# Order of the first-layer matmuls in the first edge group of each later step, on the tensor engine

A Trainium2 kernel in raw Bass, reviewed for correctness before it was run.

## The reference

~~~python
import numpy as np
import jax
import jax.numpy as jnp
def _softmax(x, axis=-1):
    return jax.nn.softmax(x, axis=axis)
def _gelu(x):
    return jax.nn.gelu(x, approximate=True)
def _silu(x):
    return jax.nn.silu(x)
def _sigmoid(x):
    return jax.nn.sigmoid(x)
def _layernorm(x, axis=-1, eps=1e-05):
    m = jnp.mean(x, axis=axis, keepdims=True)
    v = jnp.var(x, axis=axis, keepdims=True)
    return (x - m) / jnp.sqrt(v + eps)
def _scatter_add(tgt, idx, src, axis=0):
    return tgt.at[idx].add(src)
def _segment_sum(src, seg, n):
    return jax.ops.segment_sum(src, seg, n)
kernel_name = 'mk_gnn_resnorm_d1_gnn_r32_07449a'
def setup_inputs(seed: int=0):
    np.random.seed(seed)
    _w = jnp.asarray
    def _rec_inputs():
        import jax
        import jax.numpy as jnp
        _gk = jax.random.key(seed)
        x = -0.0003713 + 1 * jax.random.normal(jax.random.fold_in(_gk, 1), (3125, 128), jnp.float32)
        src = jax.random.randint(jax.random.fold_in(_gk, 2), (50000,), 0, 3125, jnp.int32)
        dst = jnp.minimum((3125 * jax.random.uniform(jax.random.fold_in(_gk, 3), (50000,)) ** 2.0).astype(jnp.int32), 99999)
        _o = jnp.argsort(dst, stable=True)
        src = src[_o]
        dst = dst[_o]
        edge_attr_4 = 0.000669165 + 0.999965 * jax.random.normal(jax.random.fold_in(_gk, 11), (50000, 4), jnp.float32)
        return (x, src, dst, edge_attr_4)
    x, src, dst, edge_attr_4 = _rec_inputs()
    def _L0_gnn_setup():
        import jax, jax.numpy as jnp
        import numpy as np
        N_NODES = 3125
        N_EDGES = 18750
        D = 128
        H = 256
        RAW = 4
        STEPS = 4
        EPS = 1e-05
        def _swish(v):
            return v * jax.nn.sigmoid(v)
        def _layernorm(v, g, b):
            m = jnp.mean(v, axis=-1, keepdims=True)
            var = jnp.var(v, axis=-1, keepdims=True)
            return (v - m) * jax.lax.rsqrt(var + EPS) * g + b
        key = jax.random.key(seed)
        ks = jax.random.split(key, 16)
        def w(k, shape, fan_in):
            return jax.random.normal(k, shape, dtype=jnp.float32) / np.sqrt(fan_in)
        x = jax.random.normal(ks[0], (N_NODES, D), dtype=jnp.float32)
        edge_index = jax.random.randint(ks[1], (2, N_EDGES), 0, N_NODES, dtype=jnp.int32)
        edge_attr_raw = jax.random.normal(ks[2], (N_EDGES, RAW), dtype=jnp.float32)
        return {'x': x, 'edge_index': edge_index, 'edge_attr_raw': edge_attr_raw, 'enc_W': w(ks[3], (RAW, D), RAW), 'enc_b': jnp.zeros((D,), jnp.float32), 'eW1': w(ks[4], (3 * D, H), 3 * D), 'eb1': jnp.zeros((H,), jnp.float32), 'eW2': w(ks[5], (H, D), H), 'eb2': jnp.zeros((D,), jnp.float32), 'eg': jnp.ones((D,), jnp.float32), 'ebeta': jnp.zeros((D,), jnp.float32), 'nW1': w(ks[6], (2 * D, H), 2 * D), 'nb1': jnp.zeros((H,), jnp.float32), 'nW2': w(ks[7], (H, D), H), 'nb2': jnp.zeros((D,), jnp.float32), 'ng': jnp.ones((D,), jnp.float32), 'nbeta': jnp.zeros((D,), jnp.float32)}
    _L0_gnn_all = _L0_gnn_setup()
    _L0_gnn_in = {k: v for k, v in _L0_gnn_all.items() if k in ('enc_W', 'enc_b', 'eW1', 'eb1', 'eW2', 'eb2', 'eg', 'ebeta', 'nW1', 'nb1', 'nW2', 'nb2', 'ng', 'nbeta')}
    del _L0_gnn_all
    return {'x': x, 'src': src, 'dst': dst, 'edge_attr_4': edge_attr_4, 'L0_gnn_enc_W': _L0_gnn_in['enc_W'], 'L0_gnn_enc_b': _L0_gnn_in['enc_b'], 'L0_gnn_eW1': _L0_gnn_in['eW1'], 'L0_gnn_eb1': _L0_gnn_in['eb1'], 'L0_gnn_eW2': _L0_gnn_in['eW2'], 'L0_gnn_eb2': _L0_gnn_in['eb2'], 'L0_gnn_eg': _L0_gnn_in['eg'], 'L0_gnn_ebeta': _L0_gnn_in['ebeta'], 'L0_gnn_nW1': _L0_gnn_in['nW1'], 'L0_gnn_nb1': _L0_gnn_in['nb1'], 'L0_gnn_nW2': _L0_gnn_in['nW2'], 'L0_gnn_nb2': _L0_gnn_in['nb2'], 'L0_gnn_ng': _L0_gnn_in['ng'], 'L0_gnn_nbeta': _L0_gnn_in['nbeta']}
def reference(x, src, dst, edge_attr_4, L0_gnn_enc_W, L0_gnn_enc_b, L0_gnn_eW1, L0_gnn_eb1, L0_gnn_eW2, L0_gnn_eb2, L0_gnn_eg, L0_gnn_ebeta, L0_gnn_nW1, L0_gnn_nb1, L0_gnn_nW2, L0_gnn_nb2, L0_gnn_ng, L0_gnn_nbeta):
    import jax
    import jax.numpy as jnp
    def _L0_gnn_ref(x, edge_index, edge_attr_raw, enc_W, enc_b, eW1, eb1, eW2, eb2, eg, ebeta, nW1, nb1, nW2, nb2, ng, nbeta):
        import jax, jax.numpy as jnp
        import numpy as np
        N_NODES = 3125
        N_EDGES = 18750
        D = 128
        H = 256
        RAW = 4
        STEPS = 4
        EPS = 1e-05
        def _swish(v):
            return v * jax.nn.sigmoid(v)
        def _layernorm(v, g, b):
            m = jnp.mean(v, axis=-1, keepdims=True)
            var = jnp.var(v, axis=-1, keepdims=True)
            return (v - m) * jax.lax.rsqrt(var + EPS) * g + b
        src = edge_index[0]
        dst = edge_index[1]
        edge_attr = _swish(edge_attr_raw @ enc_W + enc_b)
        for _ in range(STEPS):
            e_in = jnp.concatenate([edge_attr, x[src], x[dst]], axis=-1)
            e_upd = _layernorm(_swish(e_in @ eW1 + eb1) @ eW2 + eb2, eg, ebeta)
            edge_attr = edge_attr + e_upd
            agg = jax.ops.segment_sum(edge_attr, dst, num_segments=N_NODES)
            n_in = jnp.concatenate([x, agg], axis=-1)
            x = x + _layernorm(_swish(n_in @ nW1 + nb1) @ nW2 + nb2, ng, nbeta)
        return x
    edge_index = jnp.stack([src, dst])
    x = _layernorm(x + _L0_gnn_ref(x, edge_index, edge_attr_4, L0_gnn_enc_W, L0_gnn_enc_b, L0_gnn_eW1, L0_gnn_eb1, L0_gnn_eW2, L0_gnn_eb2, L0_gnn_eg, L0_gnn_ebeta, L0_gnn_nW1, L0_gnn_nb1, L0_gnn_nW2, L0_gnn_nb2, L0_gnn_ng, L0_gnn_nbeta), axis=-1)
    return x
_drawn_inputs = setup_inputs
def setup_inputs(seed=0):
    import zlib
    import numpy as np
    out = dict(_drawn_inputs(seed))
    spreads = {'L0_gnn_enc_b': (0.0, 0.1),
     'L0_gnn_eb1': (0.0, 0.1),
     'L0_gnn_eb2': (0.0, 0.1),
     'L0_gnn_eg': (1.0, 0.2),
     'L0_gnn_ebeta': (0.0, 0.1),
     'L0_gnn_nb1': (0.0, 0.738),
     'L0_gnn_nb2': (0.0, 0.487),
     'L0_gnn_ng': (1.0, 0.2),
     'L0_gnn_nbeta': (0.0, 0.1)}
    factors = {}
    for name, (base, spread) in spreads.items():
        noise = np.random.default_rng([zlib.crc32(name.encode()), seed]).standard_normal(out[name].shape)
        drawn = base * np.exp(spread * noise) if base else spread * noise
        out[name] = jnp.asarray(drawn.astype(out[name].dtype))
    for name, factor in factors.items():
        out[name] = (out[name] * factor).astype(out[name].dtype)
    return out
~~~

## The kernel before

This version passed the check below.

Parts that the change does not touch are left out, as marked.

~~~python
from contextlib import ExitStack
import concourse.bass as bass
from concourse import mybir
F32, F16, F8, I32 = mybir.dt.float32, mybir.dt.float16, mybir.dt.float8e4, mybir.dt.int32
ALU = mybir.AluOpType
ACT = mybir.ActivationFunctionType
AX = mybir.AxisListType
ds = bass.ds
P = 128
N, E = 3125, 50000
D, H, RAW, STEPS, EPS = 128, 256, 4, 4, 1e-5
TPG = 4
GE = TPG * P
G1 = -(-E // GE)
NT = -(-N // P)
NPAD = NT * P
G2 = (E + NT * (GE - 1)) // GE
G2 += G2 % 2
LAST = E - (G1 - 1) * GE
CH = 5
NCH = NT // CH
CW = CH * P
EP, EC = 125, 400
R = 4
R8 = 8
RE = 8
HOLD = 2
R12 = 12
LAG = 4
KA = 3 * RAW + 2
AW = RAW * E // EP
EVEN = 16
PARTS = ((0, EP // EVEN * EVEN), (EP // EVEN * EVEN, EP))
WHOLE = (G1 - 1) // EVEN * EVEN
EARLY = 4
SHIFTS = (16, 24, 32, 40, 48)
HALF_N = P // 2
HALF_E = GE // 2
SORT = 15616
SCRATCH = SORT + GE * 12
ARENA = SCRATCH + 6400
RSQRT_SEED = float(0x5F3759DF)
ROOT_C0, ROOT_C1, ROOT_C2 = 1.87661616, -1.25213599, 0.37552002
NEWTON_OPS = 9
def build_program(nc, attr_t, x_in, src_in, dst_in, attr_in, enc_W, enc_b, eW1, eb1, eW2, eb2, eg, ebeta,
                  nW1, nb1, nW2, nb2, ng, nbeta, out):
    ctx = ExitStack()
    with ctx:
        def sb(name, shape, dt):
            return ctx.enter_context(nc.sbuf_tensor(name, shape, dt))
        def sem(name):
            return ctx.enter_context(nc.semaphore(name))
        def dram(name, shape, dt):
            return nc.dram_tensor(name, shape, dt, kind="Internal").ap()
# ... lines 55 to 211 left out
        psum = ctx.enter_context(nc.psum_tensor("psum", [P, 8, 512], F32))
        def ps_h(k):
            return psum[:, 2 * k:2 * k + 2, :]
        def ps_v(k):
# ... lines 216 to 228 left out
        SU = Sems("setup")
        GS = Sems("general")
        Z = Sems("init")
        ES = Sems("edge")
        ND = Sems("node")
# ... lines 234 to 297 left out
        NW = 16 * 20
        NX = 16 * (N // P // 4 + 1)
        def general_sp(sp):
# ... lines 301 to 319 left out
            group_sp(sp)
            sp.wait_ge(SU("cols"), 4)
            sp.wait_ge(SU("x"), NX)
            sp.wait_ge(SU("w"), NW)
# ... lines 324 to 421 left out
        def group_dve(dve):
# ... lines 423 to 452 left out
            dve.wait_ge(SU("groupT"), 1)
            dve.tensor_copy(rel_all[:, :, 0:G2], psum[:, 2, :].rearrange("p (t g) -> p t g", t=TPG)[:, :, 0:G2]).then_inc(SU("cols"), 1)
            dve.wait_ge(SU("groupT"), 2)
            dve.tensor_copy(idx_all[:, :, :].rearrange("p g t -> p t g"),
                            psum[:, 3, :].rearrange("p (t g) -> p t g", t=TPG)[:, :, 0:G2]).then_inc(SU("cols"), 1)
            dve.wait_ge(SU("groupT"), 3)
            dve.tensor_copy(win[0:1, 0:G2], psum[0:1, 0, 128:128 + G2]).then_inc(SU("cols"), 1)
            dve.tensor_scalar(half_win[0:1, :, 0:G2], psum[0:1, 0, 2 * P:4 * P].rearrange("a (h g) -> a h g", h=2)[:, :, 0:G2], 2.0, None, ALU.mult).then_inc(SU("cols"), 1)
        def weight_parts(dve):
            chain = SU("weights")
            n = [0]
            def done(i):
                i.then_inc(chain, 1)
                n[0] += 1
                dve.wait_ge(chain, n[0])
            def centre(w, cols):
                done(dve.tensor_reduce(cols, w, AX.X, ALU.add))
                done(dve.tensor_scalar(cols, cols, -1.0 / D, None, ALU.mult))
# ... lines 471 to 495 left out
        W_OPS = 2 + 6 + 4 + 12
# ... lines 497 to 595 left out
        class Groups:
            U = R
            def __init__(self, S, lo, hi):
                self.S, self.lo, self.hi = S, lo, hi
            def loop(self, eng, body, back, ahead):
                U = self.U
# ... lines 602 to 617 left out
        class Init:
# ... lines 619 to 669 left out
            def pe(self, pe):
# ... lines 671 to 702 left out
                def project(t):
# ... lines 704 to 710 left out
                    pe.matmul(psum[:, 7, 0:H], ones16[:, :], p_bias[:, :], start=False, stop=True,
                              skip_group_check=True).then_inc(S("tab_pq"), 1)
                pe.wait_ge(S("one"), R + 2)
                turn(self.lo)
# ... lines 715 to 776 left out
            def dve(self, dve):
                S, here, count, ring = self.S, self.here, self.count, self.ring
                def matrices_of(g):
# ... lines 780 to 785 left out
                    dve.tensor_tensor(oh0[k].rearrange("p (t n) -> p t n", t=TPG),
                                      node_iota[:, :].unsqueeze(1).to_broadcast([P, TPG, P]),
                                      rel_all[:, :, g:g + 1].to_broadcast([P, TPG, P]), ALU.is_equal, saturate=False).then_inc(S("oh"), 1)
                    dve.wait_ge(S(f"rb{k}"), ring(g))
                    dve.tensor_scalar(oht0[k], rel_b[k], part_cmp[:, :], None, ALU.is_equal, saturate=False).then_inc(S("oht"), 1)
                def add_counts(g):
                    if g not in here:
# ... lines 793 to 826 left out
        class Edge(Groups):
            U = R8
# ... lines 829 to 842 left out
            def rows_sem(self, off):
                return self.S(f"rows{off % R}" if self.lo == 0 else f"extra_rows{off % R}")
            def newton_base(self, s, i, off):
                return (s * (self.per_step // 2) + i * (self.U // 2) + off // 2) * NEWTON_OPS
            def sp(self, sp, s):
                S = self.S
                c = lambda g: s * self.per_step + g + 1
                here = range(self.lo, self.hi)
                def load(g):
# ... lines 852 to 862 left out
                    for part in range(2):
                        sp.dma_start(q_win[k][:, part * H:(part + 1) * H],
                                     q_table[ds(w, P), part * H:(part + 1) * H]).then_inc(S(f"q{k}"), 16)
                def load_sum(g):
# ... lines 867 to 872 left out
                def store(g):
                    if g not in here or s == STEPS - 1:
                        return
                    k = g % R
# ... lines 877 to 888 left out
            def pool(self, pool, s):
                S = self.S
# ... lines 891 to 901 left out
            def pe_parts(self, pe, s):
                S, U = self.S, self.U
                c = lambda i, off: s * self.per_step + U * i + off + 1
                def turn(i, off):
# ... lines 906 to 909 left out
                    if self.has(i, off - 1):
                        pe.wait_ge(S("eT"), c(i, off - 1))
                    for p in range(2):
                        for t in range(TPG):
# ... lines 914 to 916 left out
                def hidden(i, off):
# ... lines 918 to 923 left out
                    fence(pe)
                    for half in range(2):
                        for p in range(2):
                            pe.matmul(ps_h(k2)[:, half, :], q_win[k][:, p * H + half * D:p * H + half * D + D], oht[k],
                                      start=p == 0, stop=False, skip_group_check=True)
                    pe.wait_ge(*self.gathered_dyn(s, i, off))
                    for t in range(TPG):
                        for half in range(2):
                            for p in range(2):
                                x = pe.matmul(ps_h(k2)[:, half, t * P:(t + 1) * P],
                                              rows[k][:, t, p * H + half * D:p * H + half * D + D], ident16[:, :],
                                              start=False, stop=False, skip_group_check=True)
                    x.then_inc(S("src"), 1)
                    pe.wait_ge(S("eT"), c(i, off))
                    for half in range(2):
                        cols = slice(half * D, (half + 1) * D)
                        for w, p in ((w1_hi, 0), (w1_hi, 1), (w1_lo, 0)):
                            x = pe.matmul(ps_h(k2)[:, half, :], w[:, cols], eT[k2][:, p, :],
                                          start=False, stop=w is w1_lo, skip_group_check=True)
                    x.then_inc(S("h"), 1)
                def output(i, off):
# ... lines 945 to 947 left out
                    if self.has(i, off - 2):
                        pe.wait_ge(S("gu"), c(i, off - 2))
                    pe.matmul(ps_v(k2), ones16[:, :], v_bias[:, :], start=True, stop=False, skip_group_check=True)
                    pe.wait_ge(S("hl"), c(i, off))
                    for t in range(TPG):
                        for half in range(2):
                            for h, w in ((hh, w2_hi), (hh, w2_lo), (hl, w2_hi)):
                                x = pe.matmul(ps_v(k2)[:, t * P:(t + 1) * P], h[k2][:, half, t * P:(t + 1) * P], w[:, half, :],
                                              start=False, stop=half == 1 and h is hl, skip_group_check=True)
                    x.then_inc(S("v"), 1)
                def node_sums(i, off):
# ... lines 959 to 966 left out
                    for t in range(TPG):
                        for p in range(2):
                            x = pe.matmul(ps_a[:, 0:P], st_out[k][:, p, t * P:(t + 1) * P], oh[k][:, t * P:(t + 1) * P],
                                          start=t == 0 and p == 0, stop=t == TPG - 1 and p == 1, skip_group_check=True)
                    x.then_inc(S("sum"), 1)
                return turn, hidden, output, node_sums
# ... lines 973 to 984 left out
            def act_parts(self, act, s):
                S, U = self.S, self.U
                c = lambda i, off: s * self.per_step + U * i + off + 1
                def silu(i, off):
# ... lines 989 to 992 left out
                    if self.has(i, off - 2):
                        act.wait_ge(S("v"), c(i, off - 2))
                    act.activation(hh[k2], ps_h(k2), ACT.Silu).then_inc(S("hh"), 1)
                    act.activation(ps_h(k2), ps_h(k2), ACT.Silu).then_inc(S("h32"), 1)
                def squares(i, off):
                    if not self.has(i, off):
# ... lines 999 to 1001 left out
                    if self.has(i, off - 2):
                        act.wait_ge(S("sq"), c(i, off - 2))
                    if off % 2 == 0 and self.has(i, off - 4):
                        act.wait_ge(S("newton"), self.newton_base(s, i, off - 4) + NEWTON_OPS)
                    for t in range(TPG):
# ... lines 1007 to 1010 left out
                def turned(i, off):
# ... lines 1012 to 1015 left out
                    if self.has(i, off - 2):
                        act.wait_ge(S("h"), c(i, off - 2))
                    act.copy(eT[k2], ps_t[:, :].rearrange("c (k e) -> c k e", k=2)).then_inc(S("eT"), 1)
                def high(i, off):
                    if not self.has(i, off):
# ... lines 1021 to 1041 left out
            def dve_slots(self, dve, s):
                S, U = self.S, self.U
                c = lambda i, off: s * self.per_step + U * i + off + 1
                def low(i, off):
# ... lines 1046 to 1050 left out
                    if self.has(i, off - 2):
                        dve.wait_ge(S("v"), c(i, off - 2))
                    dve.scalar_tensor_tensor(hl[k2], ps_h(k2), 1.0, hh[k2], ALU.mult, ALU.subtract).then_inc(S("hl"), 1)
                def gains(i, off):
                    if not self.has(i, off):
# ... lines 1056 to 1109 left out
                def slot(i, j):
                    w = window(i, j - LAG - 3)
                    low(i, j)
                    if j % 2:
# ... lines 1114 to 1124 left out
                        gains(i, j - 1)
                    else:
                        add_window(i, j - LAG - 3, w)
                        low_new(i, j - LAG - 2)
# ... lines 1129 to 1139 left out
        class Fast:
# ... lines 1141 to 1148 left out
            def loaded(self, n):
                return self.S(f"st{n % RE}"), 16 * (self.ring(n, RE) - self.before(n % RE, RE))
            def before(self, k, r):
                return len(range(k, G1, r))
# ... lines 1153 to 1163 left out
            def begin_sp(self, sp):
# ... lines 1165 to 1172 left out
                for k in range(R):
                    sp.wait_ge(Z(f"tab{k}"), 16 * len(range(k, NT, R)))
                sp.wait_ge(SU("cols"), 4)
            def encoded(self, n):
                return ps_v(n % 2) if n >= 2 else psum[:, 7, :]
            def encodes(self, pe):
                def encode(n):
# ... lines 1180 to 1188 left out
                    pe.matmul(self.encoded(n), enc14[:, :], at14[n % R][0:KA, :],
                              start=True, stop=True, skip_group_check=True).then_inc(Z("encm"), 1)
                return encode
            def begin_pe(self, pe):
# ... lines 1193 to 1201 left out
                def project(t):
# ... lines 1203 to 1205 left out
                    pe.matmul(psum[:, t % R, :], xT_all[:, t * P:(t + 1) * P], w_pq[:, :, :].rearrange("p k h -> p (k h)"),
                              start=True, stop=False, skip_group_check=True)
                    pe.matmul(psum[:, t % R, 0:H], ones16[:, :], p_bias[:, :], start=False, stop=True,
                              skip_group_check=True).then_inc(Z("tab_pq"), 1)
                encode = self.encodes(pe)
                pe.wait_ge(SU("xcopy"), 1)
# ... lines 1212 to 1214 left out
                pe.wait_ge(SU("p_bias"), 1)
                pe.wait_ge(SU("cols"), 4)
                for t in range(NT):
                    project(t)
# ... lines 1219 to 1222 left out
            def encode_acts(self, act):
# ... lines 1224 to 1230 left out
                def high(n):
                    if n >= G1:
                        return
                    act.wait_ge(Z("enc"), n + 1)
                    if n >= RE:
                        act.wait_ge(self.S("turned"), n - RE + 1)
                    act.copy(turned_in[n % RE][:, 0, :], e0f[n % 2]).then_inc(Z("hi"), 1)
                return silu, high
            def begin_act(self, act):
# ... lines 1240 to 1261 left out
            def first_matrices(self, dve):
                def matrices_of(n):
# ... lines 1264 to 1269 left out
                    dve.wait_ge(Z(f"rb{k}"), 16 * self.ring(n))
                    dve.tensor_scalar(oht[n % R12], rel_w[k], part_cmp[:, :], None, ALU.is_equal, saturate=False).then_inc(Z("oht"), 1)
                    dve.tensor_tensor(oh[n % R12].rearrange("p (t n) -> p t n", t=TPG),
                                      node_iota[:, :].unsqueeze(1).to_broadcast([P, TPG, P]),
                                      rel_all[:, :, n:n + 1].to_broadcast([P, TPG, P]), ALU.is_equal, saturate=False).then_inc(Z("oh"), 1)
                def low(n):
                    if n >= G1:
                        return
                    dve.wait_ge(Z("hi"), n + 1)
                    dve.scalar_tensor_tensor(turned_in[n % RE][:, 1, :], e0f[n % 2], 1.0, turned_in[n % RE][:, 0, :],
                                             ALU.mult, ALU.subtract).then_inc(Z("lo"), 1)
                return matrices_of, low
# ... lines 1282 to 1302 left out
            def sp(self, sp, s, node):
                S = self.S
# ... lines 1305 to 1308 left out
                def load_state(n):
                    sp.wait_ge(S("turned") if n - RE < G1 else S("new"), n - RE + 1)
                    sp.wait_ge(S(f"out{(n - G1) % R}"), 16 * self.ring(n - G1))
                    sp.dma_start(st_in[n % RE].rearrange("p k e -> p (k e)"), state[n % G1, :, :]).then_inc(S(f"st{n % RE}"), 16)
                def load_matrices(n):
                    sp.wait_ge(S("h"), n - R + 1)
                    sp.wait_ge(S("sum"), n - R12 + 1)
                    sp.dma_start(both[n % R12], matrices[n % G1, :, :]).then_inc(S(f"oh{n % R}"), 16)
                def load_rows(n):
                    k = n % R
                    if s == 0 and n >= R:
                        sp.wait_ge(S("h"), n - R + 1)
                    for h in range(2):
                        w = sp.value_load(half_win[0:1, h, n % G1:n % G1 + 1], min_val=0, max_val=2 * (N - HALF_N))
                        sp.dma_start(q_win[k][:, h * H:(h + 1) * H],
                                     q_table.rearrange("n (s e) -> (n s) e", s=2)[ds(w, P), :]).then_inc(S(f"q{k}"), 16)
                def store(n):
# ... lines 1326 to 1328 left out
                for n in range(first, first + G1 + LAG + 6):
                    if first + 3 <= n < first + G1:
                        if s:
                            load_state(n)
                            load_matrices(n)
                        elif n + 1 < G1:
                            load_inputs(n + 1)
                    if s == 0 and 3 <= n < G1 + 3:
                        store_matrices(n - 3)
                    if first <= n - LAG - 6 < first + G1 and s < STEPS - 1:
                        store(n - LAG - 6)
                    if n < first + G1:
                        load_rows(n)
                if s == 0:
                    for k in range(R):
                        sp.wait_ge(S(f"oh{k}"), 16 * self.before(k, R))
                if s < STEPS - 1:
                    for n in range(first + G1, first + G1 + 3):
                        load_state(n)
                        load_matrices(n)
                node(sp, s)
            def pool(self, pool, s):
                S = self.S
                if s:
                    for t in range(CH):
                        pool.wait_ge(ND(f"tab{t}"), 16 * NCH * s)
                else:
                    pool.wait_ge(SU("cols"), 4)
                    for k in range(R):
                        pool.wait_ge(Z(f"tab{k}"), 16 * len(range(k, NT, R)))
                for n in range(s * G1, (s + 1) * G1):
                    if n >= R:
                        pool.wait_ge(S("src"), n - R + 1)
                    for t in range(TPG):
                        if t == HOLD and n > R:
                            pool.wait_ge(S("v"), n - R)
                        pool.indirect_dma_start(
                            out=rows[n % R][:, t, :], out_offset=None, in_=p_table,
                            in_offset=bass.IndirectOffsetOnAxis(ap=idx_all[:, n % G1, t:t + 1], axis=0),
                        ).then_inc(S(f"rows{n % R}"), 16)
            def pe(self, pe, s, node):
                S = self.S
                first, last = s * G1, (s + 1) * G1 - 1
                def hidden(n):
                    k, k2 = n % R, n % 2
                    both_hot = oht[n % R12]
                    if s:
                        pe.wait_ge(S(f"oh{k}"), 16 * self.ring(n))
                    else:
                        pe.wait_ge(Z("oht"), n + 1)
                    pe.wait_ge(S(f"q{k}"), 32 * self.ring(n))
                    fence(pe)
                    for half in range(2):
                        for h in range(2):
                            pe.matmul(ps_h(k2)[:, half, h * HALF_E:(h + 1) * HALF_E],
                                      q_win[k][:, h * H + half * D:h * H + half * D + D],
                                      both_hot[:, h * HALF_E:(h + 1) * HALF_E],
                                      start=h == 0, stop=False, skip_group_check=True)
                    pe.wait_ge(*self.gathered(n))
                    for t in range(TPG):
                        for half in range(2):
                            for p in range(2):
                                x = pe.matmul(ps_h(k2)[:, half, t * P:(t + 1) * P],
                                              rows[k][:, t, p * H + half * D:p * H + half * D + D], ident16[:, :],
                                              start=False, stop=False, skip_group_check=True)
                    x.then_inc(S("src"), 1)
                    if s:
                        pe.wait_ge(S("eT"), n - G1 + 1)
                    else:
                        pe.wait_ge(Z("lo"), n + 1)
                    old = eT[k2] if s else turned_in[n % RE]
                    for half in range(2):
                        cols = slice(half * D, (half + 1) * D)
                        for w, p in ((w1_hi, 0), (w1_hi, 1), (w1_lo, 0)):
                            x = pe.matmul(ps_h(k2)[:, half, :], w[:, cols], old[:, p, :],
                                          start=False, stop=w is w1_lo, skip_group_check=True)
                    x.then_inc(S("h"), 1)
                def turn(n):
                    if not first <= n <= last or s == 0:
                        return
                    pe.wait_ge(*self.loaded(n))
                    for p in range(2):
                        for t in range(TPG):
                            m = p * TPG + t
                            x = pe.transpose(ps_t[:, m * P:(m + 1) * P], st_in[n % RE][:, p, t * P:(t + 1) * P], ident16[:, :])
                    x.then_inc(S("transposed"), 1)
                def output(n):
                    k2 = n % 2
                    if s == 0:
                        pe.wait_ge(Z("enc"), min(n + 3, G1))
                    if n >= 2:
                        pe.wait_ge(S("gu"), n - 1)
                    pe.matmul(ps_v(k2), ones16[:, :], v_bias[:, :], start=True, stop=False, skip_group_check=True)
                    pe.wait_ge(S("hl"), n + 1)
                    for t in range(TPG):
                        for half in range(2):
                            for h, w in ((hh, w2_hi), (hh, w2_lo), (hl, w2_hi)):
                                x = pe.matmul(ps_v(k2)[:, t * P:(t + 1) * P], h[k2][:, half, t * P:(t + 1) * P], w[:, half, :],
                                              start=False, stop=half == 1 and h is hl, skip_group_check=True)
                    x.then_inc(S("v"), 1)
                def turn_back(n):
                    if n < first or s:
                        return
                    if n:
                        pe.wait_ge(S("new"), n)
                    for t in range(TPG):
                        for p in range(2):
                            x = pe.matmul(ps_e[:, t * P:(t + 1) * P], turned_in[n % RE][:, p, t * P:(t + 1) * P], ident16[:, :],
                                          start=t == 0 and p == 0, stop=p == 1, skip_group_check=True)
                    x.then_inc(S("turned"), 1)
                def node_sums(n):
                    if n < first:
                        return
                    pe.wait_ge(S("el"), n + 1)
                    if n:
                        pe.wait_ge(S("added"), n)
                    if s == 0:
                        pe.wait_ge(Z("oh"), n + 1)
                    fence(pe)
                    for t in range(TPG if s == 0 else 0):
                        pe.matmul(ps_a[:, P:2 * P], ones16[:, :], oh[n % R12][:, t * P:(t + 1) * P],
                                  start=t == 0, stop=t == TPG - 1, skip_group_check=True)
                    for t in range(TPG):
                        for p in range(2):
                            x = pe.matmul(ps_a[:, 0:P], st_out[n % R][:, p, t * P:(t + 1) * P], oh[n % R12][:, t * P:(t + 1) * P],
                                          start=t == 0 and p == 0, stop=t == TPG - 1 and p == 1, skip_group_check=True)
                    x.then_inc(S("sum"), 1)
                chunk_hidden, node_output, node_tables_of = node.pe_parts(pe, s)
                def node_hidden(c):
                    if s == 0:
                        pe.wait_ge(SU("seeded"), c + 1)
                    chunk_hidden(c)
                encode = self.encodes(pe) if s == 0 else nothing
                if s:
                    pe.wait_ge(ND("plo"), NT * s)
                else:
                    pe.wait_ge(Z("tab_lo"), NT)
                    pe.wait_ge(SU("weights"), W_OPS)
# ... lines 1467 to 1504 left out
            def act(self, act, s, node):
                S = self.S
                first, last = s * G1, (s + 1) * G1 - 1
                def silu(n):
                    k2 = n % 2
                    act.wait_ge(S("h"), n + 1)
                    if n >= 2:
                        act.wait_ge(S("v"), n - 1)
                    act.activation(hh[k2], ps_h(k2), ACT.Silu).then_inc(S("hh"), 1)
                    act.activation(ps_h(k2), ps_h(k2), ACT.Silu).then_inc(S("h32"), 1)
                def squares(n):
                    k2, pair = n % 2, n // 2 % 2
                    act.wait_ge(S("v"), n + 1)
                    if n >= 2:
                        act.wait_ge(S("sq"), n - 1)
                    if n % 2 == 0 and n >= 4:
                        act.wait_ge(S("newton"), self.newton_base(n - 4) + NEWTON_OPS)
                    for t in range(TPG):
# ... lines 1523 to 1537 left out
                def turned(n):
                    if not first <= n <= last or s == 0:
                        return
                    act.wait_ge(S("transposed"), n - G1 + 1)
                    if n - 2 >= G1:
                        act.wait_ge(S("h"), n - 1)
                    act.copy(eT[n % 2], ps_t[:, :].rearrange("c (k e) -> c k e", k=2)).then_inc(S("eT"), 1)
                encode_silu, encode_high = self.encode_acts(act) if s == 0 else (nothing, nothing)
                turned(first)
                for n in range(first, last + 1):
# ... lines 1548 to 1578 left out
            def dve(self, dve, s, node):
                S = self.S
# ... lines 1581 to 1583 left out
                def low(n):
# ... lines 1585 to 1589 left out
                    if n >= 2:
                        dve.wait_ge(S("v"), n - 1)
                    dve.scalar_tensor_tensor(hl[k2], ps_h(k2), 1.0, hh[k2], ALU.mult, ALU.subtract).then_inc(S("hl"), 1)
                def gains(n):
                    if not here(n):
# ... lines 1595 to 1611 left out
                def scale(n, t):
# ... lines 1613 to 1615 left out
                    if t == 0:
                        dve.wait_ge(S("newton"), self.newton_base(n) + NEWTON_OPS)
                        dve.wait_ge(S("gu"), n + 1)
                        if s:
                            dve.wait_ge(*self.loaded(n))
                        else:
                            dve.wait_ge(S("turned"), n + 1)
                        if n >= R:
                            dve.wait_ge(S("el"), n - R + 1)
                    cols = slice(t * P, (t + 1) * P)
                    old = st_in[n % RE][:, 1, cols] if s else ps_e[:, cols]
                    x = dve.scalar_tensor_tensor(e_new[k][:, cols], gu[k][:, cols], rs[pair][:, m:m + 1], old, ALU.mult, ALU.add)
                    if t == TPG - 1 and s:
                        x.then_inc(S("scaled"), 1)
                    elif t == TPG - 1:
                        x.then_inc(S("new"), 1)
                def add_old(n):
                    if not here(n) or s == 0:
                        return
                    dve.wait_ge(S("scaled"), n - G1 + 1)
                    dve.scalar_tensor_tensor(e_new[n % R], e_new[n % R], 1.0, st_in[n % RE][:, 0, :],
                                             ALU.mult, ALU.add).then_inc(S("new"), 1)
                def low_new(n):
# ... lines 1639 to 1647 left out
                def add_window(n, w):
# ... lines 1649 to 1653 left out
                    if s == 0:
                        dve.tensor_tensor(agg_deg[:, :, ds(w, P)], agg_deg[:, :, ds(w, P)],
                                          ps_a[:, 0:2 * P].rearrange("p (k f) -> p k f", k=2), ALU.add).then_inc(S("added"), 1)
                    else:
                        dve.tensor_tensor(agg[:, ds(w, P)], agg[:, ds(w, P)], ps_a[:, 0:P], ALU.add).then_inc(S("added"), 1)
                def seed_chunk(c):
                    if s:
                        return
                    dve.wait_ge(S("added"), last + 1 if c == NCH - 1 else last - LAG - 3)
                    cols = slice(c * CW, (c + 1) * CW)
                    dve.scalar_tensor_tensor(agg[:, cols], degree[:, cols], beta_sum[:, :], agg[:, cols],
                                             ALU.mult, ALU.add).then_inc(SU("seeded"), 1)
                matrices_of, first_low = self.first_matrices(dve) if s == 0 else (nothing, nothing)
                def slot(n):
                    w = window(n - LAG - 3)
# ... lines 1669 to 1672 left out
                    if n % 2:
# ... lines 1674 to 1681 left out
                        if s:
                            add_old(n - LAG)
                        else:
                            low_new(n - LAG - 2)
                        root(n - 3, 8, 9)
                        gains(n - 1)
                    else:
                        low_new(n - LAG - 2)
                        for t in range(TPG):
# ... lines 1691 to 1694 left out
                for g in range(G1 + 4):
# ... lines 1696 to 1698 left out
                    if g in SHIFTS:
                        if s:
                            dve.wait_ge(node.S("xTp"), 2 * node.counts(s - 1, SHIFTS.index(g))[1] + 2)
                        shift(SHIFTS.index(g))
                    if g - 4 in SHIFTS and node.final:
                        add_root(SHIFTS.index(g - 4))
                update(0, nothing)
# ... lines 1706 to 1732 left out
        HALF = CW // 2
        QUARTERS = [(half, m) for half in range(2) for m in range(2)]
# ... lines 1735 to 1740 left out
        class Node:
# ... lines 1742 to 1745 left out
            def schedule(self, hidden, output, tables):
                hidden(0)
                for c in range(NCH):
                    if c + 1 < NCH:
                        hidden(c + 1)
                    output(c, lambda: tables(c - 1) if c else None)
                tables(NCH - 1)
            def pe(self, pe, s):
# ... lines 1754 to 1757 left out
            def sp(self, sp, s):
                S = self.S
# ... lines 1760 to 1781 left out
            def pe_parts(self, pe, s):
                S = self.S
                def hidden(c):
                    if not self.update:
                        return
                    a, _ = self.counts(s, c)
                    for j, (half, m) in enumerate(QUARTERS):
                        if 4 * c + j >= 2:
                            pe.wait_ge(S("act1"), 4 * a + j - 1)
                        cols = slice(c * CW + half * HALF, c * CW + (half + 1) * HALF)
                        for k, rhs in enumerate((xT_all, agg)):
                            x = pe.matmul(ps_n(c, j), nw1[:, k, m * P:(m + 1) * P], rhs[:, cols], start=k == 0, stop=k == 1)
                        x.then_inc(S("hid"), 1)
                def output(c, after):
# ... lines 1796 to 1800 left out
                    for t in range(CH):
                        pe.wait_ge(S("act1"), 4 * a + (2 if t < 2 else 4))
                        pe.matmul(ps_u(t), ones16[:, :], u_bias[:, :], start=True, stop=False, skip_group_check=True)
                        for k in range(2):
                            x = pe.matmul(ps_u(t), hN[c % 2][:, k, t * P:(t + 1) * P], nw2[:, k, :], start=False, stop=k == 1,
                                          skip_group_check=True)
                        x.then_inc(S("u"), 1)
                    after()
                def tables(c):
# ... lines 1810 to 1814 left out
                    for t in range(CH):
                        if t == CH - 1:
                            pe.wait_ge(S("xT"), 2 * b + 1)
                        elif t == 0 and c:
                            pe.wait_ge(S("xT"), 2 * b)
                        x = pe.transpose(psum[:, 3, (t % 4) * P:(t % 4 + 1) * P], x_all[:, c * CH + t, :], ident32[:, :])
                        if t >= CH - 2:
                            x.then_inc(S("xTp"), 1)
                    for t in range(CH):
                        pe.wait_ge(S("xT"), 2 * b + 1 + (t == CH - 1))
                        if t >= 3:
                            pe.wait_ge(S("plo"), CH * b + t - 2)
                        elif t < 2 and c:
                            pe.wait_ge(S("plo"), CH * b + t - 1)
                        cols = slice(c * CW + t * P, c * CW + (t + 1) * P)
                        pe.matmul(ps_p(t), xT_all[:, cols], w_pq[:, :, :].rearrange("p k h -> p (k h)"),
                                  start=True, stop=False, skip_group_check=True)
                        pe.matmul(ps_p(t)[:, 0:H], ones16[:, :], p_bias[:, :], start=False, stop=True,
                                  skip_group_check=True).then_inc(S("pq"), 1)
                return hidden, output, tables
            def act_parts(self, act, s):
                S = self.S
                def hidden(c):
# ... lines 1838 to 1840 left out
                    if c >= 2:
                        act.wait_ge(S("u"), CH * (a - 1))
                    for j, (half, m) in enumerate(QUARTERS):
                        act.wait_ge(S("hid"), 4 * a + j + 1)
                        act.activation(hN[c % 2][:, m, half * HALF:(half + 1) * HALF], ps_n(c, j), ACT.Silu,
                                       bias=nb1_col[:, m:m + 1]).then_inc(S("act1"), 1)
                def output(c, after):
# ... lines 1848 to 1883 left out
            def dve_parts(self, dve, s):
                S = self.S
# ... lines 1886 to 1933 left out
                def low(c, t):
                    if not self.tables or c < 0:
                        return
                    _, b = self.counts(s, c)
# ... lines 1938 to 2051 left out
_INS = ['x', 'src', 'dst', 'edge_attr_4', 'L0_gnn_enc_W', 'L0_gnn_enc_b', 'L0_gnn_eW1', 'L0_gnn_eb1',
        'L0_gnn_eW2', 'L0_gnn_eb2', 'L0_gnn_eg', 'L0_gnn_ebeta', 'L0_gnn_nW1', 'L0_gnn_nb1', 'L0_gnn_nW2',
        'L0_gnn_nb2', 'L0_gnn_ng', 'L0_gnn_nbeta']
def kernel(**inputs):
# ... lines 2056 to 2061 left out
    for name in _INS:
        a = _np.ascontiguousarray(inputs[name])
        arrays[f"in_{name}"] = a
        args.append(nc.dram_tensor(f"in_{name}", a.shape, _mybir.dt.from_np(a.dtype), kind="ExternalInput").ap())
    args.append(nc.dram_tensor("out_0", (N, D), _mybir.dt.float32, kind="ExternalOutput").ap())
    attr_t = _np.ascontiguousarray(_np.asarray(inputs["edge_attr_4"]).T)
    arrays["in_edge_attr_t"] = attr_t
    args.insert(0, nc.dram_tensor("in_edge_attr_t", attr_t.shape, _mybir.dt.from_np(attr_t.dtype), kind="ExternalInput").ap())
# ... lines 2070 to 2073 left out
~~~

## The change

At the start of steps 1 to 3 the tensor engine idles while the freshly written node tables go out to DRAM and return as windows and gathered rows. The edge-state product with `w1_hi`/`w1_lo` needs only the transposed state, whose load is issued before `node(sp, s)` stores the tables. The change therefore issues that product first for the first group of each such step and lets it open the accumulation in PSUM. One window matmul is kept for the end, so that "src" and "h" still have separate instructions to carry their increments. All other groups keep the old order.

~~~diff
--- before.py
+++ after.py
@@ -1371,39 +1371,51 @@
                 first, last = s * G1, (s + 1) * G1 - 1
                 def hidden(n):
                     k, k2 = n % R, n % 2
                     both_hot = oht[n % R12]
+                    early = s > 0 and n == first
+                    def old_state():
+                        if s:
+                            pe.wait_ge(S("eT"), n - G1 + 1)
+                        else:
+                            pe.wait_ge(Z("lo"), n + 1)
+                        old = eT[k2] if s else turned_in[n % RE]
+                        for half in range(2):
+                            cols = slice(half * D, (half + 1) * D)
+                            for w, p in ((w1_hi, 0), (w1_hi, 1), (w1_lo, 0)):
+                                x = pe.matmul(ps_h(k2)[:, half, :], w[:, cols], old[:, p, :],
+                                              start=early and w is w1_hi and p == 0, stop=not early and w is w1_lo,
+                                              skip_group_check=True)
+                        return x
+                    if early:
+                        old_state()
                     if s:
                         pe.wait_ge(S(f"oh{k}"), 16 * self.ring(n))
                     else:
                         pe.wait_ge(Z("oht"), n + 1)
                     pe.wait_ge(S(f"q{k}"), 32 * self.ring(n))
                     fence(pe)
+                    def old_nodes(half, h):
+                        return pe.matmul(ps_h(k2)[:, half, h * HALF_E:(h + 1) * HALF_E],
+                                         q_win[k][:, h * H + half * D:h * H + half * D + D],
+                                         both_hot[:, h * HALF_E:(h + 1) * HALF_E],
+                                         start=h == 0 and not early, stop=early and half + h == 2, skip_group_check=True)
                     for half in range(2):
                         for h in range(2):
-                            pe.matmul(ps_h(k2)[:, half, h * HALF_E:(h + 1) * HALF_E],
-                                      q_win[k][:, h * H + half * D:h * H + half * D + D],
-                                      both_hot[:, h * HALF_E:(h + 1) * HALF_E],
-                                      start=h == 0, stop=False, skip_group_check=True)
+                            if not early or half + h < 2:
+                                old_nodes(half, h)
                     pe.wait_ge(*self.gathered(n))
                     for t in range(TPG):
                         for half in range(2):
                             for p in range(2):
                                 x = pe.matmul(ps_h(k2)[:, half, t * P:(t + 1) * P],
                                               rows[k][:, t, p * H + half * D:p * H + half * D + D], ident16[:, :],
                                               start=False, stop=False, skip_group_check=True)
                     x.then_inc(S("src"), 1)
-                    if s:
-                        pe.wait_ge(S("eT"), n - G1 + 1)
+                    if early:
+                        old_nodes(1, 1).then_inc(S("h"), 1)
                     else:
-                        pe.wait_ge(Z("lo"), n + 1)
-                    old = eT[k2] if s else turned_in[n % RE]
-                    for half in range(2):
-                        cols = slice(half * D, (half + 1) * D)
-                        for w, p in ((w1_hi, 0), (w1_hi, 1), (w1_lo, 0)):
-                            x = pe.matmul(ps_h(k2)[:, half, :], w[:, cols], old[:, p, :],
-                                          start=False, stop=w is w1_lo, skip_group_check=True)
-                    x.then_inc(S("h"), 1)
+                        old_state().then_inc(S("h"), 1)
                 def turn(n):
                     if not first <= n <= last or s == 0:
                         return
                     pe.wait_ge(*self.loaded(n))
~~~

## The check

The check is the build for the chip, then a run in the instruction-level simulator with its race detector on. The run must end, and the outputs must be finite and agree with the reference within bounds. The ways it can end:

A. it passes
B. a data race: two accesses to the same memory (SBUF, PSUM or DRAM) that nothing orders, a PSUM bank conflict among them
C. a semaphore race: a wait that different increments can meet, or an increment or clear that is not ordered with a wait and can change what the wait sees
D. deadlock or hang: instructions wait on each other for ever, whether the build finds the cycle, the simulator stops, or the run times out
E. NaN or inf turns up in an output or on the way
F. wrong values: finite, but they differ from the reference by more than the check allows
G. a read of memory that was never written or still holds another tile's data, or an access out of bounds
H. the build refuses the kernel: no space, an operand or instruction that the hardware rules do not allow, or a check of the builder such as low-precision accumulation
I. the chip stops the program with an error

## The review, before the run

**Which trips change.** `early = s > 0 and n == first` holds for three calls, n = 98, 196 and 294 (G1 = 98). All are even, so k2 = 0 and the PSUM involved is banks 0 and 1. For every other n, `start=early and ...` is False, `stop=not early and w is w1_lo` is the old expression, and `old_nodes` has `start=h == 0`, `stop=False`. The old sequence is reproduced.

**Accumulation bits, early case.**
- The first matmul on each half is (w1_hi, 0), with start True and all 512 columns of the bank written. Every written-bit is therefore set.
- (w1_hi, 1) and (w1_lo, 0) have start False. `w is w1_hi and p == 0` cannot select them.
- `old_nodes` has `start=h == 0 and not early`, which is False, so it adds instead of clearing. Had the old `h == 0` stayed, the state product would have been lost.
- Terms per half: three state products, two window products (0,0), (0,1) and (1,0), (1,1), and the row products. (1,1) is skipped in the loop by `half + h < 2` and issued once at the end. Nothing is missing or doubled.

**Bank ownership, the main risk.** The first write to banks 0 and 1 now comes before the waits on `oh` and `q`, so those waits no longer protect it.
- `pe.wait_ge(ND("plo"), NT * s)` precedes the whole step on this engine. The node code itself reuses `ps_p(t)` on "plo" alone, so that count covers the table reads.
- The transpose bank is drained by the waits on "xT" up to 2b+2.
- `ps_n` is drained by "act1" up to 4a+4 in the last output. The final transposes need the updated x, which comes from `ps_u`.
- The previous edge groups released `ps_h` when `output` waited on "hl".

**Deadlock.** The "eT" wait was already inside `hidden(first)`, so `turn(first)` must already precede it on this engine. On ScalarE, `turned(first)` runs before the group loop and needs "transposed" and the old "h" count, first-1. "src" and "h" of this group are not needed for it.

**Semaphore counts.** "src" rises once, on the last row matmul. "h" rises once, on `old_nodes(1, 1)` or on the last state matmul. The "eT" target is still n - G1 + 1, and no new increment exists.

**Buffer release.** "h" now follows the last read of `q_win[k]`, the one-hot matrix and `eT[0]`. `turned(first+2)` waits for h ≥ first+1, and `load_matrices` waits for h ≥ n-R+1; both remain sufficient. `ps_t` has no wait of its own in `turn`; it relies on the previous `hidden` having waited for "eT", and that wait is now only earlier.

**Readers of ps_h.** They wait on "h", carried by the last matmul in program order. The TensorE page of the Trainium skill says matmuls complete in program order. The old code relied on the same thing for half 0.

**Stop flag, least trusted place.** `stop=early and half + h == 2` sets the flag only in bank 1, on columns 256:512. Bank 0 gets no stop in this group. The PSUM page says `last_mm` has no observable effect. All these matmuls carry `skip_group_check=True`, and `project` already leaves columns H:512 of its bank without a stop. Bank 0 gets a `stop` again in group first+2.

**fence(pe).** Its body is not shown, and it now falls inside an open accumulation. It takes no bank argument and already runs before groups in different banks, so a PSUM write there is unlikely.

**Numerics and build.** Only the fp32 summation order changes. Shapes, dtypes and operands are the old ones, `old_nodes` and `old_state` both return an instruction, and the flags are plain booleans.

Chances: A 89%, B 3%, C 1%, D 2%, E 0.5%, F 2%, G 1%, H 1%, I 0.5%.

Forecast: A

## The result

The version passed the check. It also gave the right result on a Trainium2 chip.

## An earlier try

An earlier version of this change failed with a data race:

~~~text
PsumBankConflict: PSUM bank conflict (core 0): Activation READ(psum) and the earlier PE WRITE(psum) both use PSUM bank 0, partitions 0-31, and nothing orders them: the earlier instruction is PE instruction #7366 and engine Activation is only synchronized with PE instructions through #7342. Two engines may not access one 2048-byte PSUM bank within the same 32-partition quadrant at the same time, reads included and whether or not their bytes overlap (here partitions 0-127 on PE and 0-127 on Activation): the bank is one single-ported RAM per partition and the hardware does not arbitrate. On trn2 the NEFF runs to completion and NRT reports TRAINIUM_NC_ERROR_TYPE_PSUM_COLLISION (NRT_EXEC_COMPLETED_WITH_ERR, code 1004), a colliding read can return corrupted data and a colliding Activation or DVE write is mostly dropped; measured for every pairing of a PE write, an Activation read or write and a DVE read or write in one block, clean across quadrants and across banks. Order the two with a semaphore wait, or put them on different banks. (neuron-cc's scheduler fences such pairs, in a pass concourse does not run; Tile serializes the accesses to each PSUM bank.)
[cut]
~~~

From that version to this one:

~~~diff
--- before.py
+++ after.py
@@ -1388,34 +1388,37 @@
                         return x
                     if early:
                         old_state()
                     if s:
                         pe.wait_ge(S(f"oh{k}"), 16 * self.ring(n))
                     else:
                         pe.wait_ge(Z("oht"), n + 1)
                     pe.wait_ge(S(f"q{k}"), 32 * self.ring(n))
                     fence(pe)
+                    def old_nodes(half, h):
+                        return pe.matmul(ps_h(k2)[:, half, h * HALF_E:(h + 1) * HALF_E],
+                                         q_win[k][:, h * H + half * D:h * H + half * D + D],
+                                         both_hot[:, h * HALF_E:(h + 1) * HALF_E],
+                                         start=h == 0 and not early, stop=early and half + h == 2, skip_group_check=True)
                     for half in range(2):
                         for h in range(2):
-                            pe.matmul(ps_h(k2)[:, half, h * HALF_E:(h + 1) * HALF_E],
-                                      q_win[k][:, h * H + half * D:h * H + half * D + D],
-                                      both_hot[:, h * HALF_E:(h + 1) * HALF_E],
-                                      start=h == 0 and not early, stop=False, skip_group_check=True)
+                            if not early or half + h < 2:
+                                old_nodes(half, h)
                     pe.wait_ge(*self.gathered(n))
                     for t in range(TPG):
                         for half in range(2):
                             for p in range(2):
                                 x = pe.matmul(ps_h(k2)[:, half, t * P:(t + 1) * P],
                                               rows[k][:, t, p * H + half * D:p * H + half * D + D], ident16[:, :],
-                                              start=False, stop=early and t == TPG - 1 and p == 1, skip_group_check=True)
+                                              start=False, stop=False, skip_group_check=True)
                     x.then_inc(S("src"), 1)
                     if early:
-                        pe.sem_inc(S("h"), 1)
+                        old_nodes(1, 1).then_inc(S("h"), 1)
                     else:
                         old_state().then_inc(S("h"), 1)
                 def turn(n):
                     if not first <= n <= last or s == 0:
                         return
                     pe.wait_ge(*self.loaded(n))
                     for p in range(2):
                         for t in range(TPG):
                             m = p * TPG + t
~~~

## Which parts matter

Each of these was run through the same check:

- the change without its part at lines 1395 to 1405 (from `if s:`) of the kernel before: passed the check

## Why

**The hand-over to the readers of `ps_h`.** This is the riskiest place, and the earlier try decides it. There, "h" was raised for the early group by `pe.sem_inc(S("h"), 1)`, on its own after the row matmuls. The race detector reported an Activation read of PSUM bank 0 against a PE write that nothing ordered. The PSUM page of the Trainium skill gives the reason: a sequencer-only instruction waits for earlier engine instructions to be dispatched, not to finish, so its increment is no completion signal.

The version now holds back one real matmul and raises "h" on it: `old_nodes(1, 1).then_inc(S("h"), 1)`. That matmul writes bank 1 only. Bank 0 is covered because matmuls finish in program order, which the TensorE page of the Trainium skill states. The old code relied on the same, since its last state matmul also wrote half 1. "src" still sits on the last row matmul, so each semaphore rises once per group.

**The earlier first write to banks 0 and 1.** The state product now precedes the waits on `oh` and `q`. The lines shown that still stand before it include `pe.wait_ge(ND("plo"), NT * s)` at the head of the step, the waits of the previous node phase on this engine and the "eT" wait. Earlier edge groups gave up the banks when `output` waited on "hl", provided that `low` waits for ScalarE's last write of `ps_h` in its lines that are left out. The full run, with the race detector on, reported no conflict here. Which of these waits was needed was not run.

**The written-bits.** For n = 98, 196 and 294 the matmul `(w1_hi, 0)` alone starts the accumulation, over all 512 columns of each half. The window matmuls carry `start=h == 0 and not early`, which is False there. Had `start=h == 0` stayed, the window matmul would have cleared the bits of the whole bank, and the state product would have been lost (not run).

**The terms.** `half + h < 2` skips only (1, 1), and the held-back call supplies it. Each half gets three state matmuls, two window matmuls and its row matmuls, once each.

This count rests on reading, not on the check. The run with lines 1395 to 1405 restored passed too. By the code, that kernel issues the state product twice in an early group and never issues window matmul (1, 1). So the check's bounds did not see wrong sums in three group visits out of 4 · 98 = 392. All three visits are edge group 0. With destinations drawn as 3125 · u², about 894 edges are expected to have destination 0. If groups are consecutive sorted edges, group 0 probably feeds only that node directly.

**No new cycle.** The "eT" wait only moved to the front of the same call. On ScalarE `turned(first)` stands before the group loop and needs "transposed" and at most h ≥ first - 1, which earlier groups supply. The run ended.

**Stop flags.** Bank 0 gets no `stop` in an early group, and the run accepted that.

**Not settled.** No run shows that the held-back matmul had to be a window matmul, or whether both increments could sit on one instruction. How closely the outputs match is not shown.

## On a chip

A simulator pass leaves open whether engines that are ordered only through the program order of matmuls collide on real PSUM; here a Trainium2 run gave the right result, but how closely it was compared is not shown. The PSUM page of the Trainium skill says that colliding reads can return wrong data near the edge of the overlap even without an error.

## The review in hindsight

The forecast was right. The deciding step was "They wait on "h", carried by the last matmul in program order": the earlier try differs in that, apart from the place of one window matmul and of the stop flags, and it failed with a conflict on bank 0.

The count under "Accumulation bits" ("Nothing is missing or doubled") also carried weight. The run with the old tail restored doubles one term, drops another and still passes, so this check did not protect those sums and the reading had to.

One real flaw is the ranking. "Stop flag, least trusted place" put the doubt on a flag that, by the PSUM page the same review cites, has no observable effect on hardware, while the increment on "h" is where the earlier try broke.

A small one: "the old "h" count, first-1" does not hold for n = 98, where `if n - 2 >= G1` is False and `turned` does not wait on "h" at all. This is harmless.

## What to carry to other kernels

When accumulating matmuls are reordered, check that the semaphore their readers wait on is still raised by the last matmul itself or a later matmul, or behind a wait or an explicit drain that covers it; an increment issued alone after it, with no such wait or drain between, does not mark completion, and here it gave a PSUM bank conflict. Move `start` to the new first matmul, remove it from the old one, and count every term once by hand. Do not let a passing check stand for that count when only a few trips are special: here a version that, as read, doubles one term and drops another in three group visits passed as well.
